# A change to a kernel

A Trainium2 kernel in raw Bass. Each change is traced through the code before it is run; then its result is given, and at the end why.

## The inputs

From the reference program:

~~~python
kernel_name = 'mk_audio_tower_d1_tok_audfeat256_r4_ce6d4f'
~~~

The reference program's inputs, by name, type and shape:

~~~text
x: float32 [8, 750, 64]
L0_tok_W_qry: float32 [64, 64]
L0_tok_W_key: float32 [64, 64]
L0_tok_v: float32 [64]
L0_tok_b: float32 [64]
L0_attn_q_weight: float32 [64, 64]
L0_ffn_gate_w: float32 [64, 16]
L0_ffn_gate_b: float32 [16]
L0_ffn_w1: float32 [16, 64, 128]
L0_ffn_w2: float32 [16, 64, 128]
L0_ffn_w3: float32 [16, 128, 64]
~~~

## The kernel

This version passes the check below. Parts that the changes do not touch are left out, as marked.

~~~python
from contextlib import ExitStack
import concourse.bass as bass
from concourse import mybir
F32 = mybir.dt.float32
F32R = mybir.dt.float32r
ALU = mybir.AluOpType
ACT = mybir.ActivationFunctionType
AX = mybir.AxisListType
NB, L, C = 8, 750, 64
WIN = 9
NW = L - WIN + 1
TW, NT = 108, 7
TL = NW - (NT - 1) * TW
KW = TW + WIN - 1
NPAIR = NB // 2
NWP = NT * TW
HALF = NW // 2
NQ = 372
BK = 4 * TW
SEG = 84
QW = 764
KXW = SEG * WIN
E, HID = 16, 128
TOK = NB * NW
CH, NCH = 496, 12
# ... lines 26 to 29 left out
NPE = E // 2
# ... lines 31 to 34 left out
def build(nc, x, wq_tok, wk_tok, v_tok, b_tok, q_weight, gate_w, gate_b, w1, w2, w3, out):
# ... lines 36 to 50 left out
    v_col = at("v_col", [128, 1])
    b_col = at("b_col", [128, 1])
    v_sel = at("v_sel", [128, 3, 32])
    qw_f = at("qw_f", [128, 128])
    qw_r = at("qw_r", [128, 128], F32R)
    gw_f = at("gw_f", [128, E])
    gw_r = at("gw_r", [128, 2, E], F32R)
    gb_row = at("gb_row", [TW, E])
    rank = at("rank", [TW, E])
    neg_half = at("neg_half", [TW, 2 * NT])
    w_f = [at(f"w{k}_f", [128, E * HID]) for k in (1, 2)]
    w_hi = [at(f"w{k}_hi", [128, E, HID], F32R) for k in (1, 2)]
    w_lo = [at(f"w{k}_lo", [128, E, HID], F32R) for k in (1, 2)]
    w3_s = at("w3_s", [HID, E, C])
    h_all = at("h_all", [TW, NB, NT, C])
    xn_all = at("xn_all", [TW, NB, NT, C])
    xk = at("xk", [KW, NPAIR, NT, 2, C])
    a_base = place[0]
    x_t = at("x_t", [128, 2, L])
    qb = at("qb", [128, NPAIR, QW])
    kx = at("kx", [128, NPAIR, KXW])
# ... lines 72 to 76 left out
    band_t = at("band_t", [KW, 2 * NT, TW])
# ... lines 78 to 86 left out
    k_hi = [at(f"k_hi{p}", [128, NWP], F32R) for p in range(2)]
    k_lo = [at(f"k_lo{p}", [128, NWP], F32R) for p in range(2)]
    q_s = [at(f"q_s{p}", [128, 2 * NQ], F32R) for p in range(2)]
    att = [at(f"att{p}", [TW, 2, NQ]) for p in range(2)]
# ... lines 91 to 103 left out
    r_a = at("r_a", [TW, GB * NT, E])
    r_b = at("r_b", [TW, GB * NT, E])
    r_m = at("r_m", [TW, 4, GB * NT])
    logit = at("logit", [TW, NB, NT, E])
    r_w = at("r_w", [TW, 2, GB * NT])
    zrow = at("zrow", [E, C])
    d_t = at("d_t", [NT * E, NB, TW])
    assert place[0] <= t_end
    place[0] = a_base
    sil = [at(f"sil{k}", [HID, CH]) for k in range(2)]
    prod = [at(f"prod{k}", [HID, CH]) for k in range(4)]
# ... lines 115 to 117 left out
    acc_f = at("acc_f", [128, CH])
    h2_c = at("h2_c", [YT, 4, C])
    fin = at("fin", [YT, 4, C])
    assert place[0] <= tail_base
    h2_d = nc.dram_tensor("h2_d", [TOKP, C], F32).ap()
    dt_d = nc.dram_tensor("dt_d", [E, TOKP], F32).ap()
    ps = ctx.enter_context(nc.psum_tensor("ps", [128, 8, 512], F32))
    def sem(name):
        return ctx.enter_context(nc.semaphore(name))
# ... lines 127 to 139 stand in the diff
        sem(n) for n in ("xs_loaded", "kt_ps", "khi_sb", "klo_sb", "qq_ps", "qhi_sb", "qlo_sb"))
    s_ps, sig_done, av_done, o_sb, ot_ps, h2_ready, h2_stored = (
        sem(n) for n in ("s_ps", "sig_done", "av_done", "o_sb", "ot_ps", "h2_ready", "h2_stored"))
    mean2, sq2, var2, rstd2, xn2_ready, x2t_ps, x2hi_sb, x2_ready, x3_stored = (
        sem(n) for n in ("mean2", "sq2", "var2", "rstd2", "xn2_ready", "x2t_ps", "x2hi_sb", "x2_ready", "x3_stored"))
    gate_ps, gate_sb, b_init, routed, rw_ready, disp_ready, dt_ps, dt_sb, dt_stored = (
        sem(n) for n in ("gate_ps", "gate_sb", "b_init", "routed", "rw_ready", "disp_ready", "dt_ps", "dt_sb",
                         "dt_stored"))
    pad_stored = sem("pad_stored")
    h_ready, sil_done, prod_done, out_done, scale_done, add_done, y_done, fin_done = (
        sem(n) for n in ("h_ready", "sil_done", "prod_done", "out_done", "scale_done", "add_done", "y_done",
                         "fin_done"))
    db_loaded = [sem(f"db_loaded{k}") for k in range(4)]
# ... lines 153 to 159 stand in the diff
        for p in range(NPAIR):
            for b in range(2):
                xb = x[2 * p + b]
# ... lines 163 to 168 stand in the diff
                sp.dma_start(xs[par][:, :, k, :], xn_all[:, bass.ds(b, 1), :, :].rearrange("p a t c -> p (a t) c")
                             ).then_inc(xs_loaded, 16)
        def store_h2(b):
            sp.wait_ge(h2_ready, b + 1)
            rows = h2_d[bass.ds(b * NW, (NT - 1) * TW), :].rearrange("(t p) c -> p t c", p=TW)
            sp.dma_start(rows, h2_s[:, 0:NT - 1, :]).then_inc(h2_stored, 16)
            sp.dma_start(h2_d[bass.ds(b * NW + (NT - 1) * TW, TL), :], h2_s[0:TL, NT - 1, :]).then_inc(h2_stored, 16)
        def store_x3(b):
            sp.wait_ge(x2_ready, b + 1)
            sp.dma_start(x3[:, bass.ds(b * NW, NW)].bitcast(F32), x2_s[:, 0:NW].bitcast(F32)).then_inc(x3_stored, 16)
        def step(b, par, more, tail, lag):
            if lag:
                store_x3(b - 2)
            if tail:
                store_h2(b - 1)
            if more:
                sp.wait_ge(av_done, (b + 1) * NT)
                stage_in(b + 2, par)
        sp.wait_ge(sums_read, 1)
        sp.wait_ge(xn_ready, 1)
        sp.wait_ge(xt_sb, NPAIR)
        sp.wait_ge(k_ps, NPAIR)
        stage_in(0, 0)
        stage_in(1, 1)
        sp.wait_ge(xn_ready, NPAIR)
# ... lines 194 to 196 left out
        step(0, 0, True, False, False)
        step(1, 1, True, True, False)
        with sp.Fori(0, 2) as i:
            step(i * 2 + 2, 0, True, True, True)
            step(i * 2 + 3, 1, True, True, True)
        step(6, 0, False, True, True)
        step(7, 1, False, True, True)
        def store_dt(g):
            sp.wait_ge(dt_sb, g + 1)
            for b in range(g * GB, (g + 1) * GB):
                rows = bass.AP(dt_d.tensor, dt_d.offset + b * NW, [[TW, NT - 1], [TOKP, E], [1, TW]])
                sp.dma_start(rows, d_t[0:(NT - 1) * E, b, :]).then_inc(dt_stored, 16)
                sp.dma_start(dt_d[:, b * NW + (NT - 1) * TW:(b + 1) * NW],
                             d_t[(NT - 1) * E:NT * E, b, 0:TL]).then_inc(dt_stored, 16)
        def load_db(c, p):
            src = dt_d[2 * p:2 * p + 2, bass.ds(c * CH, CH)].unsqueeze(1).broadcast_to([2, C, CH])
            sp.dma_start(db[p % 4][:], src).then_inc(db_loaded[p % 4], 16)
# ... lines 214 to 258 left out
    def _(pool):
# ... lines 260 to 282 left out
        def norm_a(p):
            h = h_all[:, bass.ds(p * 2, 2), :, :].rearrange("q b t c -> q (b t) c")
            pool.wait_ge(mean_ready, p + 1)
            nc.gpsimd.tensor_tensor(ln_c[:], h, ln_s[:, 0, :].unsqueeze(2).broadcast_to([TW, 2 * NT, C]),
                                    ALU.subtract).then_inc(pool_step, 1)
            pool.wait_ge(pool_step, p + 1)
            nc.gpsimd.tensor_tensor(ln_sq[:], ln_c[:], ln_c[:], ALU.mult).then_inc(sq_ready, 1)
        def bands(p):
            pool.wait_ge(wt_ready, p + 1)
            if p:
                pool.wait_ge(bt_ps, p * 4)
            m = band[:].rearrange("q (u r) -> q u r", r=WIN).unsqueeze(1).broadcast_to([TW, NT, 13, WIN])
            for b in range(2):
                f = wt[:, b, :, :].unsqueeze(2).broadcast_to([TW, NT, 13, WIN])
                nc.gpsimd.tensor_tensor(band_a[:, b * NT:(b + 1) * NT, :].rearrange("q n (u r) -> q n u r", r=WIN),
                                        f, m, ALU.mult).then_inc(band_ready, 1)
        def rstd_a(p):
# ... lines 300 to 310 stand in the diff
            pool.wait_ge(mean2, b + 1)
            nc.gpsimd.tensor_tensor(bn_c[:], h2_s[:], bn_s[:, 0, :].unsqueeze(2).broadcast_to([TW, NT, C]),
                                    ALU.subtract).then_inc(pool_step, 1)
            pool.wait_ge(pool_step, b + NPAIR + 1)
            nc.gpsimd.tensor_tensor(bn_sq[:], bn_c[:], bn_c[:], ALU.mult).then_inc(sq2, 1)
        def normed(b):
            pool.wait_ge(var2, b + 1)
            nc.gpsimd.tensor_tensor(bn_s[:, 3, :], bn_s[:, 2, :], neg_half[:, 0:NT], ALU.pow).then_inc(rstd2, 1)
            pool.wait_ge(rstd2, b + 1)
            pool.wait_ge(x2t_ps, b + AHEAD)
            nc.gpsimd.tensor_tensor(xn2[:], bn_c[:].unsqueeze(2).broadcast_to([TW, NT, 2, C]),
                                    bn_s[:, 3, :].unsqueeze(2).unsqueeze(3).broadcast_to([TW, NT, 2, C]),
# ... lines 323 to 333 left out
                    if not first:
                        pool.wait_ge(y_done, c)
                    nc.gpsimd.tensor_tensor(acc_f[:], acc[:], res[p % 2][:], ALU.add).then_inc(add_done, 1)
                if first and p == 2:
                    centre(NB - 1)
                if first and p == 4:
                    normed(NB - 1)
        chunk(0, True)
        with pool.Fori(1, NCH) as c:
# ... lines 343 to 378 stand in the diff
        def tanhs(p, i):
            act.wait_ge(sum_done, p * 3 + i + 1)
            v = th[:, p % 2, :].rearrange("q (r n) -> q r n", n=QW)[:, 3 * i:3 * i + 3, 8:8 + NW]
            nc.scalar.activation(v, v, ACT.Tanh).then_inc(tanh_done, 1)
        def scores_out(p):
            act.wait_ge(sc_ps, p + 1)
# ... lines 385 to 428 stand in the diff
            if j >= 2 or tail:
                act.wait_ge(av_done, b * NT + j - 1)
            nc.scalar.activation(att[n][0:tile_n(j)], ps[0:tile_n(j), 2 * n:2 * n + 2, 0:NQ],
                                 ACT.Sigmoid).then_inc(sig_done, 1)
        def x2_hi(b, bank=4):
            act.wait_ge(x2t_ps, b + 1 + AHEAD)
            act.wait_ge(x3_stored, b * 16 + DMA_AHEAD)
            act.wait_ge(gate_ps, b + AHEAD)
            act.copy(x2_s[:, 0:BK], ps[:, bank, 0:BK])
            act.copy(x2_s[:, BK:NW], ps[:, bank + 1, 0:NW - BK]).then_inc(x2hi_sb, 1)
# ... lines 439 to 442 left out
        def dispatch_out(g, bank):
            act.wait_ge(dt_ps, g + 1)
            act.copy(d_t[:, g * GB:(g + 1) * GB, :].rearrange("q b n -> q (b n)"), ps[0:NT * E, bank, 0:BK]
                     ).then_inc(dt_sb, 1)
        def step(b, par, prep, tail, lag):
            sigmoid(b, par, 0, tail)
            sigmoid(b, par, 1, tail)
            if lag:
                x2_hi(b - 2)
            sigmoid(b, par, 2, tail)
            sigmoid(b, par, 3, tail)
            if prep:
                key_hi(b + 1, 1 - par)
            else:
                dispatch_weights(0)
            sigmoid(b, par, 4, tail)
            sigmoid(b, par, 5, tail)
            if prep:
                query_hi(b + 1, 1 - par)
            sigmoid(b, par, 6, tail)
# ... lines 463 to 470 stand in the diff
            step(i * 2 + 2, 0, True, True, True)
            step(i * 2 + 3, 1, True, True, True)
        step(6, 0, True, True, True)
        step(7, 1, False, True, True)
        def silu(c, e, first):
            act.wait_ge(h_ready, c * E + e + 1)
            if not (first and e < 2):
                act.wait_ge(prod_done, c * E + e - 1)
            nc.scalar.activation(sil[e % 2][:], ps[:, e % 2, 0:CH], ACT.Silu).then_inc(sil_done, 1)
        for e in range(E):
# ... lines 481 to 484 left out
        with act.Fori(1, 2) as c:
            for e in range(E):
# ... lines 487 to 489 left out
        with act.Fori(2, 3) as c:
            for e in range(E):
                silu(c, e, False)
                if e == 3:
                    dispatch_out(1, 7)
        with act.Fori(3, NCH) as c:
            for e in range(E):
                silu(c, e, False)
# ... lines 498 to 513 stand in the diff
            if p >= 1:
                pe.wait_ge(q_sb, p)
            for h in range(2):
                last = nc.tensor.matmul(ps[:, 2 + h, 0:HALF], wq_bd[:],
                                        x_t[:, p % 2, 4 + h * HALF:4 + (h + 1) * HALF], start=True, stop=True)
            last.then_inc(q_ps, 1)
            if p >= 1:
                pe.wait_ge(k_sb, p)
            for h in range(2):
# ... lines 523 to 528 stand in the diff
            pe.wait_ge(tanh_done, p * 3 + i + 1)
            if i == 0 and p:
                pe.wait_ge(sc_sb, p)
            src = th[:, p % 2, :].rearrange("q (r n) -> q r n", n=QW)
            for h in range(2):
                for g in range(3):
                    last = nc.tensor.matmul(
                        ps[32 * g:32 * g + 32, h, 0:HALF], v_sel[:, i, :],
                        src[:, 3 * i + g, 8 + h * HALF:8 + (h + 1) * HALF], start=(i == 0), stop=(i == 2))
            if i == 2:
                last.then_inc(sc_ps, 1)
        def scores_t(p):
            pe.wait_ge(sc_sb, p + 1)
            if p:
                pe.wait_ge(wt_copied, p)
            for t in range(NT):
                bank, o = divmod(t, 4)
# ... lines 546 to 552 stand in the diff
                pe.wait_ge(band_ready, 2 * p + b + 1)
                for k in range(2):
                    for t in range(4 * k, min(4 * k + 4, NT)):
                        o = t % 4
# ... lines 557 to 564 stand in the diff
                    last = nc.tensor.matmul(ps[0:TW, 4 + b, t * C:(t + 1) * C], band_t[0:k, b * NT + t, :],
# ... lines 566 to 597 stand in the diff
            m = tile_n(j)
            if j == 0:
                pe.wait_ge(qlo_sb, b + 1)
            for h in range(2):
                cols = slice(h * NQ, (h + 1) * NQ)
                for part in (k_hi, k_lo):
                    last = nc.tensor.matmul(ps[0:m, 2 * n + h, 0:NQ], part[par][:, j * TW:j * TW + m],
                                            q_s[par][:, cols], start=part is k_hi, stop=part is k_lo)
            last.then_inc(s_ps, 1)
        def values(b, par, j):
# ... lines 608 to 612 left out
            for h in range(2):
                last = nc.tensor.matmul(ps[h * C:(h + 1) * C, 6, 0:NQ], xs[par][0:m, j, 0, :], att[n][0:m, h, :],
                                        start=(j == 0), stop=(j == NT - 1))
            last.then_inc(av_done, 1)
        def back_waits(b, lag):
            if lag:
# ... lines 619 to 625 left out
        def norm_t(b, first=4):
# ... lines 627 to 630 left out
            for t in range(NT):
                n = tile_n(t)
                bank, o = divmod(t, 4)
                last = nc.tensor.transpose(ps[:, first + bank, o * TW:o * TW + n],
                                           xn2[0:n, t, :, :].rearrange("q k c -> q (k c)"), ident[0:n, 0:n])
            last.then_inc(x2t_ps, 1)
        def gates(b, lag=False):
            if lag:
                pe.wait_ge(h2_ready, b + 2)
            pe.wait_ge(x2_ready, b + 1)
            for t in range(NT):
                last = nc.tensor.matmul(ps[0:TW, 7, t * 2 * E:(t + 1) * 2 * E], x2_s[:, t * TW:(t + 1) * TW],
                                        gw_r[:].rearrange("d k e -> d (k e)"), start=True, stop=True)
            last.then_inc(gate_ps, 1)
        def dispatch_t(g, bank):
            pe.wait_ge(disp_ready, g + 1)
            for b in range(GB):
                last = nc.tensor.transpose(ps[0:NT * E, bank, b * TW:(b + 1) * TW],
# ... lines 649 to 651 left out
        def step(b, par, prep, tail, lag):
            scores(b, par, 0)
            scores(b, par, 1)
            if lag:
                norm_t(b - 2)
            values(b, par, 0)
            if tail:
                back_waits(b - 1, lag)
            scores(b, par, 2)
            if tail:
                back(b - 1)
            values(b, par, 1)
            scores(b, par, 3)
            if prep:
                key_t(b + 1, 1 - par, lag)
            values(b, par, 2)
            scores(b, par, 4)
            values(b, par, 3)
            scores(b, par, 5)
            if prep:
                query(b + 1, 1 - par)
            values(b, par, 4)
            scores(b, par, 6)
            if lag:
                gates(b - 2, True)
            values(b, par, 5)
            if not prep:
# ... lines 679 to 689 stand in the diff
            step(i * 2 + 2, 0, True, True, True)
# ... lines 691 to 696 stand in the diff
                pe.wait_ge(prod_done, c * E + e - 1)
            xc = x3[:, bass.ds(c * CH, CH)]
            for j in range(2):
                nc.tensor.matmul(ps[:, 2 * j + k, 0:CH], w_hi[j][:, e, :], xc, start=True, stop=False)
                last = nc.tensor.matmul(ps[:, 2 * j + k, 0:CH], w_lo[j][:, e, :], xc, start=False, stop=True)
            last.then_inc(h_ready, 1)
        def project(c, p, first):
            pe.wait_ge(prod_done, c * E + 2 * p + 2)
            if not (first and p < 2):
                pe.wait_ge(scale_done, c * NPE + p - 1)
            for k in range(2):
                e = 2 * p + k
                last = nc.tensor.matmul(ps[k * C:(k + 1) * C, 4 + p % 2, 0:CH], w3_s[:, e, :], prod[e % 4][:],
# ... lines 710 to 718 left out
        def chunk(c, first=False, late=0):
# ... lines 720 to 742 left out
        chunk(0, first=True)
# ... lines 744 to 756 left out
    def _(dve):
# ... lines 758 to 765 left out
        tt, ts = nc.vector.tensor_tensor, nc.vector.tensor_scalar
        nc.vector.memset(qb[:, :, 0:8], 0.0)
        nc.vector.memset(qb[:, :, 8 + NW:QW], 0.0)
        nc.vector.memset(kx[:, :, L:KXW], 0.0)
        nc.vector.memset(sc_s[:, NW:NWP], 0.0)
        nc.vector.memset(v_sel[:], 0.0).then_inc(dve_const, 1)
        for e in range(E):
            last = nc.vector.memset(rank[:, e:e + 1], float(E - e))
        last.then_inc(dve_const, 1)
        dve.wait_ge(dve_const, 2)
        dve.wait_ge(tok_loaded, N_TOK_LOADS * 16)
        for k in range(2):
            for i in range(3):
# ... lines 779 to 789 stand in the diff
                q = qb[:, p, r:r + KXW].rearrange("q (s w) -> q s w", w=WIN)
                k = kx[:, p, :].rearrange("q (s w) -> q s w", w=WIN)[:, :, r:r + 1]
                last = tt(dst, q, k.broadcast_to([128, SEG, WIN]), ALU.add)
            last.then_inc(sum_done, 1)
        def softmax_top(p):
            dve.wait_ge(sct_ps, p + 1)
            if p:
                dve.wait_ge(band_ready, 2 * p)
            for b in range(2):
                for k in range(2):
                    n = 4 - k
                    src = ps[0:TW, 2 + k, 0:n * 96].rearrange("q (t g i) -> q t g i", t=n, g=3)
                    last = nc.vector.tensor_copy(
                        wt[:, b, 4 * k:4 * k + n, :].rearrange("q t (g i) -> q t g i", g=3),
                        src[:, :, :, 3 * b:3 * b + 3])
            last.then_inc(wt_copied, 1)
            dve.wait_ge(wt_copied, p + 1)
            chain.link(nc.vector.tensor_reduce(wt_max[:], wt_rows, AX.X, ALU.max))
            tt(wt_rows, wt_rows, wt_max[:].unsqueeze(2).broadcast_to([TW, 2 * NT, WIN]), ALU.subtract
               ).then_inc(shifted, 1)
        def softmax_end(p):
            dve.wait_ge(exp_done, p + 1)
            chain.link(nc.vector.tensor_reduce(wt_sum[:], wt_rows, AX.X, ALU.add))
# ... lines 813 to 822 stand in the diff
            chain.link(nc.vector.tensor_reduce(ln_s[:, 1, :], h, AX.X, ALU.add))
            ts(ln_s[:, 0, :], ln_s[:, 1, :], 1.0 / C, None, ALU.mult).then_inc(mean_ready, 1)
        def var_a(p):
            dve.wait_ge(sq_ready, p + 1)
            chain.link(nc.vector.tensor_reduce(ln_s[:, 1, :], ln_sq[:], AX.X, ALU.add))
            ts(ln_s[:, 2, :], ln_s[:, 1, :], 1.0 / C, 1e-5, ALU.mult, ALU.add).then_inc(var_ready, 1)
        def normed_a(p):
            dve.wait_ge(rstd_ready, p + 1)
            tt(xn_all[:, 2 * p:2 * p + 2, :, :].rearrange("q b t c -> q (b t) c"), ln_c[:],
# ... lines 832 to 845 stand in the diff
            if more and p > 0:
# ... lines 847 to 892 stand in the diff
            nc.vector.tensor_copy(o_t[:, 0:NQ], ps[0:C, 6, 0:NQ])
            nc.vector.tensor_copy(o_t[:, NQ:NW], ps[C:128, 6, 0:NW - NQ]).then_inc(o_sb, 1)
        def residual(b, chain):
            dve.wait_ge(ot_ps, b + 1 + AHEAD)
            dve.wait_ge(h2_stored, b * 32 + DMA_AHEAD)
            tt(h2_s[:], ps[0:TW, 7, 0:NT * C].rearrange("q (t c) -> q t c", c=C),
               h_all[:, bass.ds(b, 1), :, :].rearrange("q a t c -> q (a t) c"), ALU.add).then_inc(h2_ready, 1)
            dve.wait_ge(h2_ready, b + 1)
# ... lines 901 to 906 left out
        def x2_lo(b, bank=4):
            dve.wait_ge(x2hi_sb, b + 1)
            tt(x2_s[C:128, 0:BK], ps[C:128, bank, 0:BK], x2_s[C:128, 0:BK].bitcast(F32), ALU.subtract)
            tt(x2_s[C:128, BK:NW], ps[C:128, bank + 1, 0:NW - BK], x2_s[C:128, BK:NW].bitcast(F32), ALU.subtract
               ).then_inc(x2_ready, 1)
        def logits(b, chain):
            lg = logit[:, bass.ds(b, 1), :, :].rearrange("q a t e -> q (a t) e")
            dve.wait_ge(gate_ps, b + 1 + AHEAD)
            parts = ps[0:TW, 7, 0:NT * 2 * E].rearrange("q (t k e) -> q k t e", k=2, e=E)
            chain.link(tt(lg, parts[:, 0], gb_row[:].unsqueeze(1).broadcast_to([TW, NT, E]), ALU.add))
            tt(lg, parts[:, 1], lg, ALU.add).then_inc(gate_sb, 1)
        def route(g, part, chain):
            over = lambda v: v.unsqueeze(2).broadcast_to([TW, GB * NT, E])
            lg = logit[:, g * GB:(g + 1) * GB, :, :].rearrange("q b t e -> q (b t) e")
            rk = rank[:].unsqueeze(1).broadcast_to([TW, GB * NT, E])
            if part == 0:
                chain.link(nc.vector.tensor_reduce(r_m[:, 0, :], lg, AX.X, ALU.max))
                chain.link(tt(lg, lg, over(r_m[:, 0, :]), ALU.subtract))
                chain.link(nc.vector.scalar_tensor_tensor(r_b[:], lg, 0.0, rk, ALU.is_equal, ALU.mult))
            elif part == 1:
                chain.link(nc.vector.tensor_reduce(r_m[:, 1, :], r_b[:], AX.X, ALU.max))
                chain.link(tt(r_b[:], r_b[:], over(r_m[:, 1, :]), ALU.is_equal))
                chain.link(nc.vector.scalar_tensor_tensor(r_a[:], r_b[:], -BIG, lg, ALU.mult, ALU.add))
            elif part == 2:
                chain.link(nc.vector.tensor_reduce(r_m[:, 2, :], r_a[:], AX.X, ALU.max))
                chain.link(tt(r_a[:], r_a[:], over(r_m[:, 2, :]), ALU.is_equal))
                chain.link(tt(r_a[:], r_a[:], rk, ALU.mult))
            else:
                chain.link(nc.vector.tensor_reduce(r_m[:, 3, :], r_a[:], AX.X, ALU.max))
                tt(r_a[:], r_a[:], over(r_m[:, 3, :]), ALU.is_equal).then_inc(routed, 1)
        def dispatch(g, chain):
            dve.wait_ge(rw_ready, g + 1)
            dve.wait_ge(routed, g + 1)
            over = lambda v: v.unsqueeze(2).broadcast_to([TW, GB * NT, E])
            tt(r_b[:], r_b[:], over(r_w[:, 0, :]), ALU.mult)
            chain.link(tt(r_a[:], r_a[:], over(r_w[:, 1, :]), ALU.mult))
            tt(logit[:, g * GB:(g + 1) * GB, :, :].rearrange("q b t e -> q (b t) e"), r_b[:], r_a[:], ALU.add
               ).then_inc(disp_ready, 1)
        TAIL_LINKS, B_LINKS = 2, 3
        b_first = NPAIR * 5
        def step(b, par, prep, tail, lag, chain=None):
            if chain is None:
                chain = Chain(b_first if not lag else (b - 2) * B_LINKS + b_first + TAIL_LINKS)
                routing = False
            else:
                routing = True
            if tail:
                attended(b - 1)
            if routing and not prep:
                route(0, 3, chain)
            if lag:
                x2_lo(b - 2)
            if tail:
                residual(b - 1, chain)
            if routing and prep:
                dve.wait_ge(gate_sb, GB + AHEAD)
                route(0, 0, chain)
            if prep:
                key_lo(b + 1, 1 - par)
            if tail:
                variance(b - 1, chain)
            if routing and prep:
                route(0, 1, chain)
            if routing and not prep:
                dispatch(0, chain)
            if prep:
                query_lo(b + 1, 1 - par)
            if lag:
# ... lines 975 to 988 stand in the diff
            step(i * 2 + 3, 1, True, True, True)
        chain = Chain(b_first + TAIL_LINKS + 4 * B_LINKS)
        step(6, 0, True, True, True, chain)
        step(7, 1, False, True, True, chain)
        attended(NB - 1)
        def product(c, e, first):
            dve.wait_ge(sil_done, c * E + e + 1)
            if not (first and e < 4):
                dve.wait_ge(out_done, c * NPE + e // 2 - 1)
            tt(prod[e % 4][:], sil[e % 2][:], ps[:, 2 + e % 2, 0:CH], ALU.mult).then_inc(prod_done, 1)
        def scale(c, p, first):
# ... lines 1000 to 1005 left out
            dst = acc if p == 0 else res[p % 2]
            tt(dst[:], ps[:, 4 + p % 2, 0:CH], db[p % 4][:], ALU.mult).then_inc(scale_done, 1)
        def finish(c, first):
# ... lines 1009 to 1012 left out
            tt(fin[:], ps[0:YT, 6, 0:4 * C].rearrange("q (j c) -> q j c", c=C), h2_c[:], ALU.add
               ).then_inc(fin_done, 1)
        def chunk(c, first=False, late=False):
# ... lines 1016 to 1041 left out
        chunk(0, first=True)
# ... lines 1043 to 1050 left out
def kernel(**inputs):
# ... lines 1052 to 1061 left out
    out = nc.dram_tensor("out_0", (NB, NW, C), _mybir.dt.float32, kind="ExternalOutput").ap()
# ... lines 1063 to 1065 left out
~~~

## The check

Each version is built for the chip and then run in the instruction-level simulator with its race detector on. The run must end, and the outputs must be finite and agree with the reference within bounds. A version can fail by a data race, a semaphore race, a deadlock, NaN or inf, wrong values, a read of memory that it has not written, or a refusal by the build. The simulator fills memory that was never written with NaN and refuses most reads of bytes that still belong to an earlier tile.

## Change 1, to the kernel above

~~~diff
--- before.py
+++ after.py
@@ -127,13 +127,14 @@
     tok_loaded, w_loaded, pool_const, dve_const, act_const = (
         sem(n) for n in ("tok_loaded", "w_loaded", "pool_const", "dve_const", "act_const"))
     sums_read = sem("sums_read")
+    w_split = sem("w_split")
     x_loaded = [sem(f"x_loaded{p}") for p in range(NPAIR)]
     xt_ps, xt_sb, q_ps, q_sb, k_ps, k_sb = (sem(n) for n in ("xt_ps", "xt_sb", "q_ps", "q_sb", "k_ps", "k_sb"))
     sum_done, tanh_done, sc_ps, sc_sb, sct_ps, wt_copied = (
         sem(n) for n in ("sum_done", "tanh_done", "sc_ps", "sc_sb", "sct_ps", "wt_copied"))
     shifted, exp_done, wt_ready, band_ready, bt_ps = (
         sem(n) for n in ("shifted", "exp_done", "wt_ready", "band_ready", "bt_ps"))
-    bt_act, bt_dve, h_ps, h_sb = (sem(n) for n in ("bt_act", "bt_dve", "h_ps", "h_sb"))
+    bt_sb, h_ps, h_sb = (sem(n) for n in ("bt_sb", "h_ps", "h_sb"))
     mean_ready, sq_ready, var_ready, rstd_ready, xn_ready = (
         sem(n) for n in ("mean_ready", "sq_ready", "var_ready", "rstd_ready", "xn_ready"))
     xs_loaded, kt_ps, khi_sb, klo_sb, qq_ps, qhi_sb, qlo_sb = (
@@ -153,7 +154,7 @@
     h2_loaded, out_stored = sem("h2_loaded"), sem("out_stored")
     dve_step, pool_step = sem("dve_step"), sem("pool_step")
     out_rows = out.rearrange("b n c -> (b n) c")
-    N_TOK_LOADS, N_W_LOADS = 2 * 4, 2 * 5 + 2
+    N_TOK_LOADS, N_W_LOADS = 2 * 2 + 2, 2 * 5 + 2
     block = ctx.enter_context(nc.Block())
     @block.sync
     def _(sp):
@@ -163,6 +164,17 @@
                 rows = bass.AP(xb.tensor, xb.offset, [[C, KW], [TW * C, NT - 1], [1, C]])
                 sp.dma_start(xk[:, p, 0:NT - 1, b, :], rows).then_inc(x_loaded[p], 16)
                 sp.dma_start(xk[0:TL + WIN - 1, p, NT - 1, b, :], xb[(NT - 1) * TW:L, :]).then_inc(x_loaded[p], 16)
+        halves = (slice(0, C), slice(C, 128))
+        def load(dst, src):
+            sp.dma_start(dst, src).then_inc(w_loaded, 16)
+        for half in halves:
+            load(qw_f[half, 0:C], q_weight)
+            load(qw_f[half, C:128], q_weight)
+            load(gw_f[half, :], gate_w)
+            for w, dst in ((w1, w_f[0]), (w2, w_f[1])):
+                load(dst[half, :].rearrange("d (e h) -> d e h", h=HID), w.rearrange("e d h -> d e h"))
+        load(gb_row[:], gate_b.rearrange("(a e) -> a e", a=1).broadcast_to([TW, E]))
+        load(w3_s[:], w3.rearrange("e h o -> h e o"))
         def stage_in(b, par):
             sp.wait_ge(xs_loaded, b * 32)
             for k in range(2):
@@ -300,11 +312,12 @@
             pool.wait_ge(var_ready, p + 1)
             nc.gpsimd.tensor_tensor(ln_s[:, 3, :], ln_s[:, 2, :], neg_half[:], ALU.pow).then_inc(rstd_ready, 1)
         for p in range(NPAIR):
-            if p:
+            bands(p)
+            if p > 1:
+                rstd_a(p - 2)
+            if p > 0:
                 norm_a(p - 1)
-            bands(p)
-            if p:
-                rstd_a(p - 1)
+        rstd_a(NPAIR - 2)
         norm_a(NPAIR - 1)
         rstd_a(NPAIR - 1)
         def centre(b):
@@ -343,36 +356,30 @@
             chunk(c, False)
     @block.scalar
     def _(act):
-        def col(v):
-            return v.rearrange("(p a) -> p a", a=1)
+        def twice(v):
+            return v.rearrange("(a p b) -> a p b", a=1, b=1).broadcast_to([2, C, 1])
         halves = (slice(0, C), slice(C, 128))
+        act.dma_start(b_col[:], twice(b_tok)).then_inc(tok_loaded, 16)
+        act.dma_start(v_col[:], twice(v_tok)).then_inc(tok_loaded, 16)
         act.wait_ge(pool_const, 2)
         for half in halves:
             act.dma_start(wq_bd[half, half], wq_tok).then_inc(tok_loaded, 16)
             act.dma_start(wk_bd[half, half], wk_tok).then_inc(tok_loaded, 16)
-            act.dma_start(b_col[half, :], col(b_tok)).then_inc(tok_loaded, 16)
-            act.dma_start(v_col[half, :], col(v_tok)).then_inc(tok_loaded, 16)
-        def load(dst, src):
-            act.dma_start(dst, src).then_inc(w_loaded, 16)
-        for half in halves:
-            load(qw_f[half, 0:C], q_weight)
-            load(qw_f[half, C:128], q_weight)
-            load(gw_f[half, :], gate_w)
-            for w, dst in ((w1, w_f[0]), (w2, w_f[1])):
-                load(dst[half, :].rearrange("d (e h) -> d e h", h=HID), w.rearrange("e d h -> d e h"))
-        load(gb_row[:], gate_b.rearrange("(a e) -> a e", a=1).broadcast_to([TW, E]))
-        load(w3_s[:], w3.rearrange("e h o -> h e o"))
-        for p in range(NPAIR):
+        def tokens_out(p):
             act.wait_ge(xt_ps, p + 1)
             if p >= 2:
                 act.wait_ge(k_ps, p - 1)
-            act.copy(x_t[:, p % 2, 0:BK], ps[:, 0, 0:BK])
-            act.copy(x_t[:, p % 2, BK:L], ps[:, 1, 0:L - BK]).then_inc(xt_sb, 1)
+            bank = 6 * (p % 2)
+            act.copy(x_t[:, p % 2, 0:BK], ps[:, bank, 0:BK])
+            act.copy(x_t[:, p % 2, BK:L], ps[:, bank + 1, 0:L - BK]).then_inc(xt_sb, 1)
+        def projected(p):
             act.wait_ge(q_ps, p + 1)
             if p == 0:
                 act.wait_ge(tok_loaded, N_TOK_LOADS * 16)
             nc.scalar.activation(qb[:, p, 8:8 + NW].rearrange("q (h n) -> q h n", h=2), ps[:, 2:4, 0:HALF],
                                  ACT.Identity, bias=b_col[:]).then_inc(q_sb, 1)
+            act.wait_ge(k_ps, p + 1)
+            act.copy(kx[:, p, 0:L].rearrange("q (h n) -> q h n", h=2), ps[:, 4:6, 0:L // 2]).then_inc(k_sb, 1)
         def exps(p):
             act.wait_ge(shifted, p + 1)
             nc.scalar.activation(wt[:], wt[:], ACT.Exp).then_inc(exp_done, 1)
@@ -385,44 +392,59 @@
             if p:
                 act.wait_ge(sct_ps, p)
             act.copy(sc_s[:, 0:NW].rearrange("q (h n) -> q h n", h=2), ps[0:96, 0:2, 0:HALF]).then_inc(sc_sb, 1)
-        def bands_out(p, b):
-            act.wait_ge(bt_ps, p * 4 + 2 * b + 1)
-            act.copy(band_t[:, 7 * b:7 * b + 4, :].rearrange("q t n -> q (t n)"),
-                     ps[0:KW, 4 + 2 * b, 0:BK]).then_inc(bt_act, 1)
+        def bands_out(p):
+            for b in range(2):
+                for k in range(2):
+                    n = 4 - k
+                    act.wait_ge(bt_ps, p * 4 + 2 * b + k + 1)
+                    last = act.copy(band_t[:, 7 * b + 4 * k:7 * b + 4 * k + n, :].rearrange("q t n -> q (t n)"),
+                                    ps[0:KW, 4 + 2 * b + k, 0:n * TW])
+            last.then_inc(bt_sb, 1)
         def sums_out(p):
             act.wait_ge(h_ps, p + 1)
             act.copy(h_all[:, 2 * p:2 * p + 2, :, :].rearrange("q b t c -> q b (t c)"),
                      ps[0:TW, 4:6, 0:NT * C]).then_inc(h_sb, 1)
-        for i in range(3):
-            tanhs(0, i)
-        for p in range(NPAIR + 1):
+        tokens_out(0)
+        tokens_out(1)
+        projected(0)
+        tokens_out(2)
+        projected(1)
+        tanhs(0, 0)
+        tokens_out(3)
+        projected(2)
+        tanhs(0, 1)
+        projected(3)
+        tanhs(0, 2)
+        for p in range(NPAIR):
+            more = p + 1 < NPAIR
             if p > 0:
                 exps(p - 1)
-            if p < NPAIR:
-                scores_out(p)
-            if p < NPAIR - 1:
+            if more:
                 tanhs(p + 1, 0)
+            if p > 1:
+                sums_out(p - 2)
+            if more:
+                tanhs(p + 1, 1)
+            scores_out(p)
             if p > 0:
-                bands_out(p - 1, 0)
-                bands_out(p - 1, 1)
-            if p < NPAIR - 1:
-                tanhs(p + 1, 1)
+                bands_out(p - 1)
+            if more:
                 tanhs(p + 1, 2)
-            if p == 0:
+            if p == 1:
                 act.wait_ge(w_loaded, N_W_LOADS * 16)
                 act.copy(qw_r[:], qw_f[:]).then_inc(act_const, 1)
                 act.copy(gw_r[:, 0, :], gw_f[:]).then_inc(act_const, 1)
                 for k in range(2):
                     act.copy(w_hi[k][:].rearrange("d e h -> d (e h)"), w_f[k][:]).then_inc(act_const, 1)
-            if p > 0:
-                sums_out(p - 1)
-        def key_hi(b, par):
+        exps(NPAIR - 1)
+        sums_out(NPAIR - 2)
+        def key_hi(b, par, bank=4):
             act.wait_ge(kt_ps, b + 1)
-            act.copy(k_hi[par][:, 0:BK], ps[:, 4, 0:BK])
-            act.copy(k_hi[par][:, BK:NW], ps[:, 5, 0:NW - BK]).then_inc(khi_sb, 1)
-        def query_hi(b, par):
+            act.copy(k_hi[par][:, 0:BK], ps[:, bank, 0:BK])
+            act.copy(k_hi[par][:, BK:NW], ps[:, bank + 1, 0:NW - BK]).then_inc(khi_sb, 1)
+        def query_hi(b, par, bank=4):
             act.wait_ge(qq_ps, b + 1)
-            act.copy(q_s[par][:].rearrange("q (h n) -> q h n", h=2), ps[:, 4:6, 0:NQ]).then_inc(qhi_sb, 1)
+            act.copy(q_s[par][:].rearrange("q (h n) -> q h n", h=2), ps[:, bank:bank + 2, 0:NQ]).then_inc(qhi_sb, 1)
         def sigmoid(b, par, j, tail):
             n = (par + j) % 2
             act.wait_ge(s_ps, b * NT + j + 1)
@@ -463,8 +485,10 @@
             if not prep:
                 dispatch_out(0, 4)
         act.wait_ge(sums_read, 1)
-        key_hi(0, 0)
-        query_hi(0, 0)
+        key_hi(0, 0, 0)
+        bands_out(NPAIR - 1)
+        query_hi(0, 0, 0)
+        sums_out(NPAIR - 1)
         step(0, 0, True, False, False)
         step(1, 1, True, True, False)
         with act.Fori(0, 2) as i:
@@ -498,16 +522,17 @@
     @block.tensor
     def _(pe):
         pe.wait_ge(pool_const, 11)
-        for p in range(NPAIR):
+        def tokens_t(p):
             pe.wait_ge(x_loaded[p], 64)
-            if p >= 1:
-                pe.wait_ge(xt_sb, p)
+            if p >= 2:
+                pe.wait_ge(xt_sb, p - 1)
             for t in range(NT):
                 n = TW if t < NT - 1 else L - t * TW
                 bank, o = divmod(t, 4)
-                last = nc.tensor.transpose(ps[:, bank, o * TW:o * TW + n],
+                last = nc.tensor.transpose(ps[:, 6 * (p % 2) + bank, o * TW:o * TW + n],
                                            xk[0:n, p, t, :, :].rearrange("q b c -> q (b c)"), ident[0:n, 0:n])
             last.then_inc(xt_ps, 1)
+        def project_in(p):
             if p == 0:
                 pe.wait_ge(tok_loaded, N_TOK_LOADS * 16)
             pe.wait_ge(xt_sb, p + 1)
@@ -523,6 +548,11 @@
                 last = nc.tensor.matmul(ps[:, 4 + h, 0:L // 2], wk_bd[:],
                                         x_t[:, p % 2, h * (L // 2):(h + 1) * (L // 2)], start=True, stop=True)
             last.then_inc(k_ps, 1)
+        tokens_t(0)
+        for p in range(NPAIR):
+            if p + 1 < NPAIR:
+                tokens_t(p + 1)
+            project_in(p)
         pe.wait_ge(q_sb, NPAIR)
         pe.wait_ge(k_sb, NPAIR)
         def token_scores(p, i):
@@ -546,7 +576,7 @@
                 last = nc.tensor.transpose(ps[0:TW, 2 + bank, o * 96:o * 96 + 96], sc_s[:, t * TW:(t + 1) * TW],
                                            ident[0:96, 0:96])
             last.then_inc(sct_ps, 1)
-        def window_sums(p):
+        def bands_t(p):
             if p:
                 pe.wait_ge(h_sb, p)
             for b in range(2):
@@ -557,8 +587,8 @@
                         last = nc.tensor.transpose(ps[0:KW, 4 + 2 * b + k, o * TW:(o + 1) * TW],
                                                    band_a[:, b * NT + t, 0:KW], ident[0:TW, 0:TW])
                     last.then_inc(bt_ps, 1)
-            pe.wait_ge(bt_act, (p + 1) * 2)
-            pe.wait_ge(bt_dve, (p + 1) * 2)
+        def window_sums(p):
+            pe.wait_ge(bt_sb, p + 1)
             for b in range(2):
                 for t in range(NT):
                     k = tile_n(t) + WIN - 1
@@ -566,32 +596,34 @@
                                             xk[0:k, p, t, b, :], start=True, stop=True)
             last.then_inc(h_ps, 1)
         pe.wait_ge(dve_const, 3)
-        for p in range(NPAIR + 1):
-            if p < NPAIR:
-                token_scores(p, 0)
+        for p in range(NPAIR):
+            token_scores(p, 0)
             if p > 0:
                 scores_t(p - 1)
-            if p < NPAIR:
-                token_scores(p, 1)
-                token_scores(p, 2)
+            token_scores(p, 1)
+            if p > 1:
+                window_sums(p - 2)
+            token_scores(p, 2)
             if p > 0:
-                window_sums(p - 1)
-        def key_t(b, par, lag=False):
+                bands_t(p - 1)
+        scores_t(NPAIR - 1)
+        window_sums(NPAIR - 2)
+        def key_t(b, par, lag=False, first=4):
             if lag:
                 pe.wait_ge(x2_ready, b - 2)
             pe.wait_ge(xs_loaded, (b + 1) * 32)
             for t in range(NT):
                 n = tile_n(t)
                 bank, o = divmod(t, 4)
-                last = nc.tensor.transpose(ps[:, 4 + bank, o * TW:o * TW + n],
+                last = nc.tensor.transpose(ps[:, first + bank, o * TW:o * TW + n],
                                            xs[par][0:n, t, :, :].rearrange("q k c -> q (k c)"), ident[0:n, 0:n])
             last.then_inc(kt_ps, 1)
-        def query(b, par):
+        def query(b, par, first=4):
             pe.wait_ge(klo_sb, b + 1)
             for h in range(2):
                 cols = slice(h * NQ, (h + 1) * NQ)
-                nc.tensor.matmul(ps[:, 4 + h, 0:NQ], qw_r[:], k_hi[par][:, cols], start=True, stop=False)
-                last = nc.tensor.matmul(ps[:, 4 + h, 0:NQ], qw_r[:], k_lo[par][:, cols], start=False, stop=True)
+                nc.tensor.matmul(ps[:, first + h, 0:NQ], qw_r[:], k_hi[par][:, cols], start=True, stop=False)
+                last = nc.tensor.matmul(ps[:, first + h, 0:NQ], qw_r[:], k_lo[par][:, cols], start=False, stop=True)
             last.then_inc(qq_ps, 1)
         def scores(b, par, j):
             n = (par + j) % 2
@@ -679,11 +711,13 @@
                 pe.wait_ge(x2_ready, NB - 2)
                 dispatch_t(0, 4)
             values(b, par, 6)
-        pe.wait_ge(h_sb, NPAIR)
+        key_t(0, 0, first=0)
+        bands_t(NPAIR - 1)
         pe.wait_ge(act_const, 4)
         pe.wait_ge(dve_const, 4)
-        key_t(0, 0)
-        query(0, 0)
+        query(0, 0, 0)
+        window_sums(NPAIR - 1)
+        pe.wait_ge(h_sb, NPAIR)
         step(0, 0, True, False, False)
         step(1, 1, True, True, False)
         with pe.Fori(0, 2) as i:
@@ -691,6 +725,7 @@
             step(i * 2 + 3, 1, True, True, True)
         step(6, 0, True, True, True)
         step(7, 1, False, True, True)
+        pe.wait_ge(w_split, 1)
         def expert(c, e, first):
             k = e % 2
             if not (first and e < 2):
@@ -779,11 +814,10 @@
                 last = nc.vector.tensor_copy(v_sel[k * C:(k + 1) * C, i, 3 * k + i:3 * k + i + 1],
                                              v_col[k * C:(k + 1) * C, :])
         last.then_inc(dve_const, 1)
-        for p in range(NPAIR):
-            dve.wait_ge(k_ps, p + 1)
-            nc.vector.tensor_copy(kx[:, p, 0:L].rearrange("q (h n) -> q h n", h=2), ps[:, 4:6, 0:L // 2]
-                                  ).then_inc(k_sb, 1)
         def sums(p, i):
+            if i == 0:
+                dve.wait_ge(q_sb, p + 1)
+                dve.wait_ge(k_sb, p + 1)
             for g in range(3):
                 r, o = 3 * g + i, (3 * i + g) * QW
                 dst = th[:, p % 2, o + r:o + r + KXW].rearrange("q (s w) -> q s w", w=WIN)
@@ -813,10 +847,6 @@
             chain.link(nc.vector.reciprocal(wt_sum[:], wt_sum[:]))
             tt(wt_rows, wt_rows, wt_sum[:].unsqueeze(2).broadcast_to([TW, 2 * NT, WIN]), ALU.mult
                ).then_inc(wt_ready, 1)
-        def bands(p, b):
-            dve.wait_ge(bt_ps, p * 4 + 2 * b + 2)
-            nc.vector.tensor_copy(band_t[:, 7 * b + 4:7 * b + 7, :].rearrange("q t n -> q (t n)"),
-                                  ps[0:KW, 5 + 2 * b, 0:3 * TW]).then_inc(bt_dve, 1)
         def mean_a(p):
             dve.wait_ge(h_sb, p + 1)
             h = h_all[:, 2 * p:2 * p + 2, :, :].rearrange("q b t c -> q (b t) c")
@@ -832,14 +862,10 @@
                ln_s[:, 3, :].unsqueeze(2).broadcast_to([TW, 2 * NT, C]), ALU.mult).then_inc(xn_ready, 1)
         wt_rows = wt[:].rearrange("q b t r -> q (b t) r")
         chain = Chain(0)
-        dve.wait_ge(q_sb, NPAIR)
-        dve.wait_ge(k_sb, NPAIR)
         for i in range(3):
             sums(0, i)
-        for p in range(NPAIR + 1):
+        for p in range(NPAIR):
             more = p + 1 < NPAIR
-            if p > 1:
-                mean_a(p - 2)
             if p > 0:
                 softmax_top(p - 1)
                 softmax_end(p - 1)
@@ -847,46 +873,44 @@
                 dve.wait_ge(sc_ps, p)
             if more:
                 sums(p + 1, 0)
-            if p > 1:
-                var_a(p - 2)
-            if p > 0:
-                bands(p - 1, 0)
+            if p > 2:
+                var_a(p - 3)
             if more:
                 sums(p + 1, 1)
-            if p > 0:
-                bands(p - 1, 1)
+            if p > 2:
+                normed_a(p - 3)
+            if p > 1:
+                mean_a(p - 2)
             if more:
                 sums(p + 1, 2)
-                if p + 1 == NPAIR - 1:
-                    dve.wait_ge(act_const, 4)
-                    tt(qw_r[C:128, :], qw_f[C:128, :], qw_r[C:128, :].bitcast(F32), ALU.subtract)
-                    last = tt(gw_r[:, 1, :], gw_f[:], gw_r[:, 0, :].bitcast(F32), ALU.subtract)
-            if p == NPAIR - 1:
-                for k in range(2):
-                    last = tt(w_lo[k][:].rearrange("d e h -> d (e h)"), w_f[k][:],
-                              w_hi[k][:].rearrange("d e h -> d (e h)").bitcast(F32), ALU.subtract)
-                last.then_inc(dve_const, 1)
+            if p == NPAIR - 2:
+                dve.wait_ge(act_const, 4)
+                tt(qw_r[C:128, :], qw_f[C:128, :], qw_r[C:128, :].bitcast(F32), ALU.subtract)
+                tt(gw_r[:, 1, :], gw_f[:], gw_r[:, 0, :].bitcast(F32), ALU.subtract).then_inc(dve_const, 1)
                 dve.wait_ge(sum_done, NPAIR * 3)
                 for par in range(2):
                     nc.vector.memset(k_hi[par][:, NW:NWP].bitcast(F32), 0.0)
                     last = nc.vector.memset(k_lo[par][:, NW:NWP].bitcast(F32), 0.0)
                 last.then_inc(sums_read, 1)
-            if p > 1:
-                normed_a(p - 2)
+        softmax_top(NPAIR - 1)
+        softmax_end(NPAIR - 1)
+        var_a(NPAIR - 3)
+        normed_a(NPAIR - 3)
+        mean_a(NPAIR - 2)
         def pads():
             nc.vector.memset(x2_s[:, NW:NWP].bitcast(F32), 0.0)
             nc.vector.memset(x3[:, TOK:TOKP].bitcast(F32), 0.0)
             nc.vector.memset(zrow[:], 0.0)
             nc.vector.memset(o_t[:, NW:NWP], 0.0).then_inc(b_init, 1)
-        def key_lo(b, par):
+        def key_lo(b, par, bank=4):
             dve.wait_ge(khi_sb, b + 1)
-            tt(k_lo[par][:, 0:BK], ps[:, 4, 0:BK], k_hi[par][:, 0:BK].bitcast(F32), ALU.subtract)
-            tt(k_lo[par][:, BK:NW], ps[:, 5, 0:NW - BK], k_hi[par][:, BK:NW].bitcast(F32), ALU.subtract
+            tt(k_lo[par][:, 0:BK], ps[:, bank, 0:BK], k_hi[par][:, 0:BK].bitcast(F32), ALU.subtract)
+            tt(k_lo[par][:, BK:NW], ps[:, bank + 1, 0:NW - BK], k_hi[par][:, BK:NW].bitcast(F32), ALU.subtract
                ).then_inc(klo_sb, 1)
-        def query_lo(b, par):
+        def query_lo(b, par, bank=4):
             dve.wait_ge(qhi_sb, b + 1)
             low = q_s[par][C:128, :].rearrange("q (h n) -> q h n", h=2)
-            tt(low, ps[C:128, 4:6, 0:NQ], low.bitcast(F32), ALU.subtract).then_inc(qlo_sb, 1)
+            tt(low, ps[C:128, bank:bank + 2, 0:NQ], low.bitcast(F32), ALU.subtract).then_inc(qlo_sb, 1)
         def attended(b):
             dve.wait_ge(av_done, (b + 1) * NT)
             dve.wait_ge(ot_ps, b + AHEAD)
@@ -975,14 +999,21 @@
                 logits(b - 2, chain)
             if routing and prep:
                 route(0, 2, chain)
-        key_lo(0, 0)
-        query_lo(0, 0)
+        key_lo(0, 0, 0)
+        query_lo(0, 0, 0)
+        var_a(NPAIR - 2)
+        normed_a(NPAIR - 2)
+        mean_a(NPAIR - 1)
         pads()
-        mean_a(NPAIR - 1)
+        key_lo(1, 1)
         var_a(NPAIR - 1)
+        query_lo(1, 1)
         normed_a(NPAIR - 1)
+        for k in range(2):
+            last = tt(w_lo[k][:].rearrange("d e h -> d (e h)"), w_f[k][:],
+                      w_hi[k][:].rearrange("d e h -> d (e h)").bitcast(F32), ALU.subtract)
+        last.then_inc(w_split, 1)
         assert chain.n == b_first
-        step(0, 0, True, False, False)
         step(1, 1, True, True, False)
         with dve.Fori(0, 2) as i:
             step(i * 2 + 2, 0, True, True, True)
~~~

### Trace

1. Hunks in order.
- Semaphores: `w_split` is new; `bt_sb` replaces `bt_act` and `bt_dve`.
- `N_TOK_LOADS` becomes 6.
- SP takes over the weight loads on `w_loaded`.
- Pool reorders `bands`, `rstd_a`, `norm_a` (`ln_c`, `ln_s`, `ln_sq`).
- ACT loads `b_col` and `v_col` once each through `twice`; `tokens_out` alternates banks 0,1 and 6,7; `projected` also copies K to `kx`; `bands_out` copies all four band banks; the loop is reordered; `key_hi`/`query_hi` gain a bank argument.
- PE splits `tokens_t`/`project_in` and `bands_t`/`window_sums`; the first `key_t`/`query` use banks 0,1; `w_split` is awaited before the experts.
- DVE loses the `kx` copies and `bands`, delays layer norm, moves the weight splits, and inlines `step(0, ...)`.

2. Load counts. `b_col` 1, `v_col` 1, then two per half gives 6, so the 96 is met exactly. `w_loaded`: five per half is 10, plus `gb_row` and `w3_s`, 12. Each semaphore is awaited only at its total. `twice` gives [2, 64, 1] against a [128, 1] destination, the same form as `load_db`, whose source is [2, C, CH]. 128 elements on each side, each destination named once.

3. Token front end. PE: t0, t1, pi0, t2, pi1, t3, pi2, pi3. ACT: out0, out1, pr0, out2, pr1, tanh(0,0), out3, pr2, tanh(0,1), pr3, tanh(0,2). May t2 overwrite banks 0,1 before they are read? `pe.wait_ge(xt_sb, p - 1)` gives 1, so out0 is done. t3 waits for 2, so out1 has emptied 6,7. Slot `x_t[:, 0]` is rewritten by out2 after `k_ps` 1, so both projections of pair 0 have read it. pi1 waits `q_sb` 1 and `k_sb` 1, both from pr0, which precedes out2. No cycle: out2 needs t2, which precedes pi1. `tanhs(0, 0)` needs `sum_done` 1, and `sums(0,0)` asks only for `q_sb` 1 and `k_sb` 1.

4. `kx` now comes from ACT: banks 4:6, two runs of 375 into `kx[:, p, 0:L]`. DVE zeroes only `L:KXW`, a disjoint range. `sums` waits `k_sb` p+1 at i = 0, before its first read of the pair. PSUM read by ACT into SBUF fp32 is legal.

5. Attention loop, first trips. ACT p=0: tanh(1,0), tanh(1,1), scores_out(0), tanh(1,2). DVE p=0 supplies sums 4..6 unconditionally after pair 1 is projected. PE p=1: ts(1,0) needs `sc_sb` 1; scores_t(0); ts(1,1); ts(1,2); bands_t(0) needs `band_ready` 1 and 2. Those need exps(0), first in ACT p=1, after sums that DVE p=0 made. Then DVE waits `sc_ps` 1 and makes sums 7..9; ACT does tanh(2,0), tanh(2,1), scores_out(1), bands_out(0) with `bt_ps` 1..4, tanh(2,2). All move.

6. Middle trip, p=2. PE: ts(2,0), scores_t(1), ts(2,1), window_sums(0) on `bt_sb` 1, ts(2,2), bands_t(1) on `h_sb` 1. ACT: exps(1), tanh(3,0), sums_out(0) on `h_ps` 1, tanh(3,1), scores_out(2), bands_out(1), tanh(3,2). DVE's mean_a(0) sits before sums(3,2) and needs `h_sb` 1; sums_out(0) needs only window_sums(0), which follows ts(2,1) on tanh 8, made in ACT p=1. So tanh(3,2) gets its sum 12. `act_const` 4 comes from ACT p=1.

7. Last trip and exit. ACT p=3: exps(2), sums_out(1), scores_out(3), bands_out(2). PE bands_t(2) waits `h_sb` 2, window_sums(1) being earlier. Then PE scores_t(3), window_sums(2), key_t(0) on banks 0,1, bands_t(3) on `h_sb` 3, query(0), window_sums(3), `h_sb` 4. ACT: exps(3), sums_out(2), key_hi(0), bands_out(3), query_hi(0), sums_out(3). DVE: softmax(3), var/normed(1), mean(2), key_lo(0), query_lo(0). key_t(0) needs `xs_loaded` 32, fed after `xn_ready` 1 and `sums_read`, both by DVE p=3. No circular wait.

8. Pool: bands0; bands1, norm0; bands2, rstd0, norm1; bands3, rstd1, norm2; rstd2, norm3, rstd3. DVE p=3 runs softmax(2), var(0), normed(0), mean(1). var(0) needs `sq_ready` 1 from norm0; normed(0) needs rstd0 behind bands2, whose `wt_ready` 3 and `bt_ps` 8 are already due. Can norm1 overwrite `ln_c` while normed(0) reads it? It waits `mean_ready` 2, from mean(1), queued behind normed(0) on strict-FIFO DVE. `ln_s[:, 0]` is rewritten by mean(1) after var(0) has seen `sq_ready` 1, so norm0 has read it.

9. Band banks 4 to 7. window_sums(p) overwrites 4,5 after `bt_sb` p+1, incremented by the last of four ACT copies. bands_t(p) waits `h_sb` p. `band_t` is rewritten by bands_out(p) after `bt_ps`, whose transposes follow window_sums(p-1). bands_t(0) follows `k_sb` 4 and, through pi3, `xt_sb` 4, so 6,7 are drained.

10. Banks 0,1 for key_t(0): scores_out(3) has read them, since scores_t(3) waited `sc_sb` 4. query(0) waits `klo_sb` 1, after both readers. scores(0,0,0) waits `qlo_sb` 1. Banks 2,3, taken by scores(0,0,1), were read by softmax_top(3), which DVE ran before key_lo(0). key_t(1) reuses 4,5 after `h_sb` 4.

11. DVE's `step(0, 0, True, False, False)` held only key_lo(1,1) and query_lo(1,1); both are inlined. key_lo(1,1) needs `khi_sb` 2 from ACT step 0, which needs PE key_t(1) and `xs_loaded` 64, and stage_in(1,1) reads pair 0. SP's later wait for `xn_ready` 4 blocks nothing in PE step 0 that is printed. Chain links: five per pair, 20, equal to `b_first`.

12. Splits. `dve_const` reaches 4 with the `gw_r` split, before query(0). `w_lo` is finished before `w_split`, which PE awaits before any expert. `act_const` 4 covers `w_hi` and, through ACT, `w_f`.

13. Overlays are the residue. The `k_hi`/`k_lo` tail memsets now run at p=2, guarded by `sum_done` 12, which covers every read of `qb` and `kx` and, through `k_sb`, of `x_t`. Would they meet `th`? From `a_base`, `x_t`, `qb`, `kx` cover 6000 + 12224 + 12096 = 30320 bytes; `k_hi` and `k_lo` take 12096 and `q_s` 5952. They could sit wholly inside. The resets among lines 78 to 103 are left out, so an overlap with `th` or `band_t` cannot be excluded, and none is shown.

14. Weighing: counts, bank handovers and waits all close, and no arithmetic changed. The riskiest new access is key_t(0) and query(0) in banks 0,1 while band work still runs, closed by scores_t(3)'s `pe.wait_ge(sc_sb, p + 1)` and by `klo_sb`/`qlo_sb`. The remaining doubt is a data race through the unseen overlay of `k_hi`, `k_lo` or `q_s`. The forecast is a pass.

Verdict before the run: it passes the check (chance of passing: 84 in 100).

### Result

The version passed the check.

## Why change 1 passed

A near version failed with a data race:

~~~text
PsumBankConflict: PSUM bank conflict (core 0): Activation READ(ps) and the earlier PE WRITE(ps) both use PSUM bank 4, partitions 0-31, and nothing orders them: the earlier instruction is PE instruction #144 and engine Activation is only synchronized with PE instructions through #134.
Prior Instruction I-1492 :  PE Matmult out=[dt.float32@ps_set+2372:[[4096, 116], [1, 108]]] in=[dt.float32@ident_49_set:[[128, 108], [1, 108]], dt.float32@band_a_81_set+351:[[1638, 108], [1, 116]]] start_tensor_calc=True stop_tensor_calc=True is_transpose=True tile_size=(128, 128) tile_position=(0, 0)  update:S[bt_ps]++1
[cut]
~~~

From that version to this one:

~~~diff
--- before.py
+++ after.py
@@ -578,6 +578,6 @@
             last.then_inc(sct_ps, 1)
         def bands_t(p):
-            if p > 1:
-                pe.wait_ge(h_sb, p - 1)
+            if p:
+                pe.wait_ge(h_sb, p)
             for b in range(2):
                 pe.wait_ge(band_ready, 2 * p + b + 1)
~~~

The easiest break is banks 4 and 5, which now pass between two PE functions. PE runs `window_sums(p - 2)` and then `bands_t(p - 1)` in one trip, so the transposes of pair q follow the window sums of pair q-1 into the same banks. ACT empties those sums in `sums_out`, which reads `ps[0:TW, 4:6, 0:NT * C]` and only then increments `h_sb`.

The line that keeps it right is `pe.wait_ge(h_sb, p)` under `if p:` in `bands_t`: pair q waits until the sums of pair q-1 are copied out. The near version waited for `p - 1`, and not at all for pair 1, so PE could write the bands while ACT still had to read.

The message fits. Its prior PE write is a transpose from `band_a` at offset 351 (3 × 117) into 2372 = 2048 + 324, which is bank 4 at tile 3, the last of its group and carrying `bt_ps`. Counted from one in the printed PE code, `window_sums(0)` ends at instruction #134 and the fourth transpose of `bands_t(1)` is #144, so the ACT read is that of `sums_out(0)`, which waits only for `h_ps` 1. The rule is the PSUM page's: two engines on one bank and quadrant must be ordered. The message applies it.

The trace in hindsight. No conclusion proved false here, but step 7 places `sums_read` in DVE p=3, while the code increments it under `if p == NPAIR - 2:`, in trip 2, as step 13 says; it only comes sooner. Step 9 decided the case: "`bands_t(p)` waits `h_sb` p" is the very line whose weakening raced. It states the wait without saying that `sums_out` must first read banks 4 and 5, and step 14 ranked banks 0 and 1 as riskier; the near run points to banks 4 and 5. Recounts agree: 6 token loads (96), 12 weight loads, 20 chain links, 30320 bytes for `x_t`, `qb` and `kx`.

Step 13 rested on left-out lines about the overlay of `k_hi`, `k_lo` and `q_s`, and step 11 on the printed part of SP and PE. The pass settles both doubts for the simulated run; it settles nothing for the chip.

To carry over. When a PSUM producer is split and software-pipelined, recount for each bank the wait that stands before its next writer: it must cover the evacuation of the latest pair written there, not the one before.
